# A change to a kernel

A Trainium2 kernel in raw Bass. Each change is traced through the code before it is run; then its result is given, and at the end why.

## The inputs

From the reference program:

~~~python
kernel_name = 'mk_xattn_seq_d2_seqx_r4_7daf2f'
~~~

The reference program's inputs, by name, type and shape:

~~~text
x: float32 [8, 256, 512]
ctx_2048: float32 [8, 256, 512]
mask_1x1xSxS2_fc1: float32 [1, 1, 256, 256]
mask_Bx1xSxS2_ff1: float32 [8, 1, 256, 256]
mask_Bx1x2048_bf1: bool [8, 1, 512]
L0_xattn_ln1_s: float32 [512]
L0_xattn_ln1_b: float32 [512]
L0_xattn_w_qkv: float32 [512, 1536]
L0_xattn_b_qkv: float32 [1536]
L0_xattn_w_ao: float32 [512, 512]
L0_xattn_b_ao: float32 [512]
L0_xattn_ln2_s: float32 [512]
L0_xattn_ln2_b: float32 [512]
L0_xattn_w_q: float32 [512, 512]
L0_xattn_b_q: float32 [512]
L0_xattn_w_kv: float32 [512, 1024]
L0_xattn_b_kv: float32 [1024]
L0_xattn_w_co: float32 [512, 512]
L0_xattn_b_co: float32 [512]
L0_xattn_ln3_s: float32 [512]
L0_xattn_ln3_b: float32 [512]
L0_xattn_w1: float32 [512, 2048]
L0_xattn_b1: float32 [2048]
L0_xattn_w2: float32 [2048, 512]
L0_xattn_b2: float32 [512]
L1_xattn_Wq: float32 [256, 256]
L1_xattn_bq: float32 [256]
L1_xattn_Wk: float32 [256, 256]
L1_xattn_bk: float32 [256]
L1_xattn_Wv: float32 [256, 256]
L1_xattn_bv: float32 [256]
~~~

## The kernel

This version passes the check below. Parts that the changes do not touch are left out, as marked.

~~~python
import concourse.bass as bass
from concourse import mybir
from contextlib import ExitStack
F32 = mybir.dt.float32
F32R = mybir.dt.float32r
U8 = mybir.dt.uint8
ALU = mybir.AluOpType
ACT = mybir.ActivationFunctionType
AX = mybir.AxisListType
P = 128
B, S, H = 8, 256, 512
NT = S // P
KT = H // P
# ... lines 14 to 19 left out
class SbufMap:
    def __init__(self, nc, prefix, offset=SB_BASE):
        self.nc, self.prefix, self.offset, self.where = nc, prefix, offset, {}
    def __call__(self, n, shape, dtype=F32, at=None):
# ... lines 24 to 26 left out
        start = self.offset if at is None else at
        t = self.nc.alloc_sbuf_tensor_at(f"{self.prefix}_{n}", shape, dtype, offset=start)
        self.where[n] = start
        self.offset = max(self.offset, (start + size + 31) // 32 * 32)
        return t
def counted_to(engine, value):
    return value if isinstance(value, int) else engine.to_reg(value)
class Semaphores:
    def __init__(self, nc):
        self.nc, self.all = nc, []
    def __call__(self, n):
        self.all.append(self.nc.alloc_semaphore(n))
        return self.all[-1]
    def free(self):
        self.nc.clear_and_free_semaphores(self.all)
class Section:
    pass
def attention(nc, take_sem, x_in, x_mid, x_out, context, masks, w_qkv, w_out, bias_qk, bias_v, bias_o,
              ln_s, ln_b):
    name = "attn"
    G = 2 * B
    NQK = 8
    PAIRS = NH // 2
    GROUPS = NH // HPG
# ... lines 51 to 56 stand in the diff
    with ExitStack() as ctx:
        sb = SbufMap(nc, name)
        def pb(n, shape):
            return ctx.enter_context(nc.psum_tensor(f"{name}_{n}", shape, F32))
        def sem(n):
            return take_sem(f"{name}_{n}")
        w_raw = sb("w_raw", [P, KT, 3 * H])
        w_lo = sb("w_lo", [P, KT, 3 * H], F32R, at=sb.where["w_raw"])
        wo_raw = sb("wo_raw", [P, KT, H])
        wo_lo = sb("wo_lo", [P, KT, H], F32R, at=sb.where["wo_raw"])
        w_hi = sb("w_hi", [P, KT, 3 * H], F32R)
        wo_hi = sb("wo_hi", [P, KT, H], F32R)
        bqk = [sb(f"bqk{i}", [P, NQK]) for i in range(2)]
        lns = [sb(f"lns{i}", [P, KT]) for i in range(2)]
        lnb = [sb(f"lnb{i}", [P, KT]) for i in range(2)]
        bv_row = sb("bv_row", [P, H])
        bo_row = sb("bo_row", [P, H])
        ident = sb("ident", [P, P])
        neg_half = sb("neg_half", [P, NT])
        x_ln = sb("x_ln", [P, NT, H])
        x_res = sb("x_res", [P, NT, H])
        stats = sb("stats", [P, NT, 6])
        mean_var = sb("mean_var", [P, NT, 2])
        rstd = sb("rstd", [P, NT])
        y_hi = sb("y_hi", [P, KT, S], F32R)
        y_lo = sb("y_lo", [P, KT, S], F32R)
        c_nat = sb("c_nat", [P, NT, H])
        c_hi = sb("c_hi", [P, KT, S], F32R)
        c_lo = sb("c_lo", [P, KT, S], F32R)
        qk_hi = sb("qk_hi", [P, NQK, S], F32R)
        qk_lo = sb("qk_lo", [P, NQK, S], F32R)
# ... lines 88 to 103 left out
        y = x_ln[:, :, :].rearrange("p j d -> p (j d)").rearrange("p (k s) -> p k s", k=KT)
# ... lines 105 to 121 left out
        z_made, turned, y_made = sem("z_made"), sem("turned"), sem("y_made")
        y_hi_made, y_lo_made = sem("y_hi_made"), sem("y_lo_made")
        qk_summed, qk_hi_made, qk_lo_made = sem("qk_summed"), sem("qk_hi_made"), sem("qk_lo_made")
        stacked = [sem(f"stacked{i}") for i in range(2)]
        k_stacked = [sem(f"k_stacked{i}") for i in range(2)]
        v_summed, v_made = sem("v_summed"), sem("v_made")
# ... lines 128 to 134 left out
        def w_src(a, c):
            src = w_qkv[a][:, c * H:c * H + H] if c < 3 else w_out[a]
            return src.rearrange("(k p) n -> p k n", p=P)
# ... lines 138 to 142 left out
            return DMA * (HALF_DMAS + STACK_DMAS * g)
        def stack_half(engine, half, kind, done):
            n = 2 * (2 * half + kind)
            dst = (q_stack, k_stack)[kind]
            blocks = ((qk_hi, qk_lo, qk_hi), (qk_hi, qk_hi, qk_lo))[kind]
            for r, src in enumerate(blocks):
                for i in range(HPG):
                    engine.dma_start(
                        dst[HD * r:HD * r + HD, 8 * half + i:8 * half + 8:HPG, :].bitcast(F32),
                        src[HD * i:HD * i + HD, n:n + 2, :].bitcast(F32)
                    ).then_inc(done, DMA)
    def sync(sp, mlp):
        def load_x(g, kind):
            src = x_mid[g - B] if kind else x_in[g]
            sp.dma_start(x_ln[:, :, :], rows(src)).then_inc(x_loaded, DMA)
        def load_res(g, kind):
            src = x_mid[g - B] if kind else x_in[g]
            sp.dma_start(x_res[:, :, :], rows(src)).then_inc(res_loaded, DMA)
        def store(g, kind):
            sp.wait_ge(x_made, NT * g + NT)
            dst = x_out[g - B] if kind else x_mid[g]
            sp.dma_start(rows(dst), x_res[:, :, :]).then_inc(stored, DMA)
        def load_c(g):
            sp.dma_start(c_nat[:, :, :], rows(context[g - B])).then_inc(c_loaded, DMA)
# ... lines 167 to 180 stand in the diff
        for c in range(4):
            sp.dma_start(w_part(w_raw, wo_raw, c), w_src(0, c)).then_inc(w_loaded[0][c], DMA)
            if c == 0:
                sp.dma_start(bqk[0][:, :], bias_qk[0]).then_inc(bqk_loaded, DMA)
            if c == 2:
                sp.dma_start(bv_row[:, :], bias_v[0].broadcast_to([P, H])).then_inc(rows_loaded[0], DMA)
                sp.dma_start(bo_row[:, :], bias_o[0].broadcast_to([P, H])).then_inc(rows_loaded[0], DMA)
                load_res(0, 0)
                load_mask(masks[0][0])
        sp.wait_ge(y_lo_made, 1)
        load_x(1, 0)
        for half in range(2):
            sp.wait_ge(qk_lo_made, 4 * half + 2)
            stack_half(sp, half, 0, stacked[half])
        for a, d in ((lns[1], ln_s[1]), (lnb[1], ln_b[1])):
            sp.dma_start(a[:, :], d).then_inc(ln_loaded, DMA)
        sp.dma_start(bqk[1][:, :], bias_qk[1]).then_inc(bqk_loaded, DMA)
        def step(g, kinds, first=False, last=False, more=True):
            if more:
                if kinds[2]:
                    if kinds[1]:
                        sp.wait_ge(c_turned, 2 * (g + 2 - B))
                    load_c(g + 2)
                if kinds[1]:
                    sp.wait_ge(c_lo_made, g + 2 - B)
                else:
# ... lines 207 to 219 stand in the diff
        step(0, (0, 0, 0), first=True)
        with sp.Fori(1, B - 2) as g:
            step(g, (0, 0, 0))
        step(B - 2, (0, 0, 1))
        step(B - 1, (0, 1, 1))
        step(B, (1, 1, 1))
        with sp.Fori(B + 1, G - 2) as g:
            step(g, (1, 1, 1))
        mlp.load_constants(sp)
        mlp.load_x(sp, 0)
        step(G - 2, (1, 1, 1), more=False)
        step(G - 1, (1, 1, 1), last=True, more=False)
        sp.wait_ge(scored, PAIRS * G)
        mlp.load_w(sp, 4)
        mlp.load_w(sp, 5)
        mlp.load_x(sp, 1)
        sp.wait_ge(o_summed, NT * G)
        mlp.load_w(sp, 6)
        mlp.load_w(sp, 7)
        mlp.load_res(sp, 0)
        store(G - 1, 1)
        sp.wait_ge(stored, DMA * G)
    def gpsimd(pool, mlp):
        nc.gpsimd.memset(ident[:, :], 0.0).then_inc(ident_made, 1)
# ... lines 244 to 248 left out
        def make_rstd(g):
            n_mv_made = counted_to(pool, NT * g + NT)
            n_z_made = counted_to(pool, NT * g)
# ... lines 252 to 260 left out
        def round_y(g, first=False):
            n_y_made = counted_to(pool, KT * g + KT)
            n_v_summed = counted_to(pool, NT * g)
# ... lines 264 to 269 left out
        def round_c(g):
            n_c_copied = counted_to(pool, 2 * (g - B) + 2)
            n_v_summed = counted_to(pool, NT * g)
# ... lines 273 to 282 left out
        def round_cx(g, first=False):
            n_cx_made = counted_to(pool, GROUPS * g + GROUPS)
            n_o_summed = counted_to(pool, NT * g)
# ... lines 286 to 291 left out
        def load_w(c):
            if c < 2:
                pool.wait_ge(qk_summed, NQK * (B - 1) + 6 + 2 * c)
# ... lines 295 to 299 left out
        def load_rows():
            pool.wait_ge(v_made, NT * B)
# ... lines 302 to 307 left out
        stack_half(nc.gpsimd, 0, 1, k_stacked[0])
# ... lines 309 to 312 left out
        stack_half(nc.gpsimd, 1, 1, k_stacked[1])
# ... lines 314 to 327 left out
        step(0, first=True)
# ... lines 329 to 333 left out
        step(B - 1, True)
        load_rows()
        step(B, True)
        with pool.Fori(B + 1, G - 2) as g:
            step(g, True)
        round_y(G - 1)
        round_cx(G - 3)
        round_c(G - 1)
        mlp.make_rstd(pool, 0)
        bias_res(G - 2)
        pool.wait_ge(v_summed, NT * G)
        mlp.load_w(nc.gpsimd, 0)
        mlp.load_w(nc.gpsimd, 1)
        mlp.load_w(nc.gpsimd, 2)
        pool.wait_ge(stacked[0], stacked_by(G - 1))
        pool.wait_ge(stacked[1], stacked_by(G - 1))
        mlp.load_w(nc.gpsimd, 3)
        mlp.round_y(pool, 0, 0)
        round_cx(G - 2)
        bias_res(G - 1)
        mlp.round_g(pool, 0, 0)
        round_cx(G - 1)
    def scalar(act, mlp):
        def round_w(a, c):
# ... lines 358 to 367 stand in the diff
        def copy_c(g):
            act.wait_ge(y_lo_made, g + 1)
            for i in range(2):
                act.wait_ge(c_turned, 2 * (g - B) + i + 1)
                nc.scalar.activation(y[:, 2 * i:2 * i + 2, :], ps_p4[:, 2 * i:2 * i + 2, :],
                                     ACT.Copy).then_inc(c_copied, 1)
        def round_qk(g, c, a, first=False):
            kind, tiles = CHUNKS[c]
            for i, t in enumerate(tiles):
                n = 2 * c + i
                act.wait_ge(qk_summed, NQK * g + n + 1)
                if i == 0 and c % 2 == 0 and not first:
                    act.wait_ge(stacked[c // 2], stacked_by(g - 1))
                col = 4 * kind + t
                nc.scalar.activation(qk_hi[:, n, :], ps_p[:, i, 0:S], ACT.Identity,
                                     bias=bqk[a][:, col:col + 1]).then_inc(qk_hi_made, 1)
        def exps(g, u, first=False):
            if u % 2 == 0 and not (first and u < 4):
                act.wait_ge(recip_made, GROUPS * g + u // 2 - 1)
            for i in range(4):
                h, t = i // 2, i % 2
                act.wait_ge(masked, 4 * (PAIRS * g + u) + i + 1)
                col = 2 * (u % 2) + h
                nc.scalar.activation(sc[:, u % NS, h, t, :], sc[:, u % NS, h, t, :], ACT.Exp,
                                     bias=neg_max[:, u % NS, h, t:t + 1], scale=-1.0,
                                     accum_out=sums[:, (u // 2) % 2, t, col:col + 1]
                                     ).then_inc(exped, 1)
        def copy_probs(g, u, first=False):
            grp = u // 2
            if u % 2 == 0 and not (first and grp < 2):
                act.wait_ge(pv_summed, GROUPS * g + grp - 1)
            act.wait_ge(probs_turned, 2 * (PAIRS * g + u) + 2)
            nc.scalar.activation(probs_t[:, grp % 2, 2 * (u % 2):2 * (u % 2) + 2, :, :],
                                 ps_t[:, :, :, :], ACT.Copy).then_inc(probs_made, 1)
        def copy_recip(g, grp):
            act.wait_ge(recip_turned, GROUPS * g + grp + 1)
            if not (isinstance(g, int) and g == 0 and grp == 0):
                act.wait_ge(cx_made, GROUPS * g + grp)
            nc.scalar.activation(recip_t[:, :], ps_r[:, 0:S], ACT.Copy).then_inc(recip_copied, 1)
        act.wait_ge(ln_loaded, 2 * DMA)
        round_w(0, 0)
        scale_y(0, 0)
        round_w(0, 1)
        act.wait_ge(bqk_loaded, DMA)
        round_qk(0, 0, 0, True)
        round_w(0, 2)
        for c in range(1, 4):
            round_qk(0, c, 0, True)
        round_w(0, 3)
# ... lines 417 to 424 stand in the diff
                    copy_probs(g - 1, PAIRS - 2 + u)
                exps(g, u, first)
                if u in (0, 2) and not first:
# ... lines 428 to 440 stand in the diff
                if last and u >= 4:
                    mlp.round_w(act, u - 4)
        step(0, 0, 0, first=True)
        with act.Fori(1, B - 1) as g:
            step(g, 0, 0)
        act.wait_ge(ln_loaded, 4 * DMA)
        act.wait_ge(bqk_loaded, 2 * DMA)
        step(B - 1, 0, 1, reload=True)
        step(B, 1, 1)
        round_w(1, 3)
        with act.Fori(B + 1, G - 1) as g:
            step(g, 1, 1)
        step(G - 1, 1, 1, last=True)
        copy_probs(G - 1, PAIRS - 2)
        copy_recip(G - 1, GROUPS - 2)
        mlp.gelus(act, 0, 0)
        copy_probs(G - 1, PAIRS - 1)
        copy_recip(G - 1, GROUPS - 1)
    def vector(dve, mlp):
        def split_w(a, c):
            dve.wait_ge(w_hi_made, 4 * a + c + 1)
            nc.vector.tensor_tensor(w_part(w_lo, wo_lo, c), w_part(w_raw, wo_raw, c),
                                    w_part(w_hi, wo_hi, c).bitcast(F32), ALU.subtract
                                    ).then_inc(w_lo_made, 1)
        def norm_stats(g):
            dve.wait_ge(x_loaded, DMA * g + DMA)
            for j in range(NT):
                nc.vector.bn_stats(stats[:, j, :], x_ln[:, j, :]).then_inc(stats_made, 1)
            for j in range(NT):
                n_stats_made = counted_to(dve, NT * g + j + 1)
# ... lines 471 to 473 left out
        def normalise(g):
            dve.wait_ge(rstd_made, g + 1)
            for j in range(NT):
                nc.vector.tensor_scalar(x_ln[:, j, :], x_ln[:, j, :], mean_var[:, j, 0:1],
# ... lines 478 to 487 left out
        def split_qk(g, c, a):
            kind, tiles = CHUNKS[c]
            for i, t in enumerate(tiles):
                n = 2 * c + i
                dve.wait_ge(qk_hi_made, NQK * g + n + 1)
# ... lines 493 to 497 left out
        def bias_v_rows(g, par, j, first=False):
# ... lines 499 to 501 left out
            nc.vector.tensor_tensor(v[:, par, j, :], ps_p[:, j, :], bv_row[:, :], ALU.add
                                    ).then_inc(v_made, 1)
        def make_mask(n, scored_before):
            dve.wait_ge(mask_loaded, DMA * n + DMA)
            if scored_before is not None:
# ... lines 507 to 511 left out
        def mask_scores(g, u, first=False, a=0):
# ... lines 513 to 525 left out
            n_multiplied = counted_to(dve, PAIRS * g + u + 1)
# ... lines 527 to 544 left out
        def scale_cx(g, grp, first=False):
# ... lines 546 to 556 left out
            dve.wait_ge(res_biased, g + 1)
            for j in range(NT):
                dve.wait_ge(o_summed, NT * g + j + 1)
                nc.vector.tensor_tensor(x_res[:, j, :], ps_p[:, j, :], x_res[:, j, :], ALU.add
                                        ).then_inc(x_made, 1)
        norm_stats(0)
        normalise(0)
        split_w(0, 0)
        split_y(0)
        split_w(0, 1)
        dve.wait_ge(bqk_loaded, DMA)
        split_qk(0, 0, 0)
        split_w(0, 2)
        for c in range(1, 4):
            split_qk(0, c, 0)
        norm_stats(1)
        normalise(1)
        dve.wait_ge(rows_loaded[0], 2 * DMA)
        make_mask(0, None)
        split_w(0, 3)
        def step(g, par, a, next_a, first=False, last=False, more=True, second=False, reload=False):
            for u in range(PAIRS):
                mask_scores(g, u, first, a)
                if u < NT:
# ... lines 581 to 587 stand in the diff
                if u in (3, 5, 7):
                    recips(g, (u - 3) // 2)
                if u in (1, 3) and not first:
# ... lines 591 to 599 stand in the diff
                if u == 4 and not first:
                    split_cx(g - 1)
                if u == 4 and next_a and not last:
# ... lines 603 to 609 stand in the diff
                if last and u == 3:
                    mlp.split_y(dve, 0, 0)
                if last and u >= 4:
                    mlp.split_w(dve, u - 4)
                if isinstance(g, int) and g == G - 2 and u == 6:
                    mlp.norm_stats(dve, 0)
                if isinstance(g, int) and g == G - 2 and u == 7:
                    mlp.normalise(dve, 0)
            if next_a and not last:
                make_mask(g + 2 - B, g + 1)
        step(0, 0, 0, 0, first=True)
        step(1, 1, 0, 0, second=True)
        with dve.Fori(1, B // 2 - 1) as i:
            step(2 * i, 0, 0, 0)
            step(2 * i + 1, 1, 0, 0)
        step(B - 2, 0, 0, 0)
        dve.wait_ge(bqk_loaded, 2 * DMA)
        step(B - 1, 1, 0, 1, reload=True)
        step(B, 0, 1, 1)
        split_w(1, 3)
        step(B + 1, 1, 1, 1)
        with dve.Fori(B // 2 + 1, B - 1) as i:
            step(2 * i, 0, 1, 1)
            step(2 * i + 1, 1, 1, 1)
        step(G - 2, 0, 1, 1, more=False)
        step(G - 1, 1, 1, 1, last=True, more=False)
        scale_cx(G - 1, GROUPS - 2)
        recips(G - 1, GROUPS - 1)
        mlp.split_g(dve, 0, 0)
        scale_cx(G - 1, GROUPS - 1)
        split_cx(G - 1)
        mlp.split_w(dve, 4)
        mlp.split_g(dve, 0, 1)
        add_res(G - 1)
    def tensor(pe, mlp):
        def passes(out, lhs, rhs, l_slice, r_slice, steps, done):
            n = 0
            for k in range(steps):
                for a, w in ((0, 0), (1, 0), (0, 1)):
                    ins = nc.tensor.matmul(out, l_slice(lhs[a], k), r_slice(rhs[w], k),
# ... lines 650 to 657 stand in the diff
                    for j in range(NT):
# ... lines 659 to 669 stand in the diff
        def project_qk(g, c, a, after_o=None):
            kind, tiles = CHUNKS[c]
            src = (c_hi, c_lo) if a and kind else (y_hi, y_lo)
            if c < 2:
                pe.wait_ge(w_lo_made, 4 * a + kind + 1)
            if c == 0:
                pe.wait_ge(y_lo_made, g + 1)
            if c == 1 and a:
                pe.wait_ge(c_lo_made, g + 1 - B)
            for i, t in enumerate(tiles):
                if c == 0 and a:
                    pe.wait_ge(c_copied, 2 * (g - B) + i + 1)
                if c == 2 and after_o is not None:
                    pe.wait_ge(x_made, NT * after_o + i + 1)
                if c > 0:
                    pe.wait_ge(qk_lo_made, NQK * g + 2 * c - 1 + i)
                col = (4 * kind + t) * P
                passes(ps_p[:, i, 0:S], (w_hi, w_lo), src, lambda w, k: w[:, k, col:col + P],
                       lambda a, k: a[:, k, :], KT, qk_summed)
        def project_v(g, a, j):
            src = (c_hi, c_lo) if a else (y_hi, y_lo)
            pe.wait_ge(w_lo_made, 4 * a + 3)
            pe.wait_ge(qk_lo_made, NQK * g + NQK - 1 + j)
            passes(ps_p[:, j, :], src, (w_hi, w_lo), lambda a, k: a[:, k, j * P:j * P + P],
                   lambda w, k: w[:, k, 2 * H:3 * H], KT, v_summed)
        def project_o(g, a, j, left=None):
            if j == 0:
                pe.wait_ge(w_lo_made, 4 * a + 4)
                pe.wait_ge(cx_lo_made, g + 1)
            if left is not None:
                pe.wait_ge(qk_lo_made, left + j)
            passes(ps_p[:, j, :], (cx_hi, cx_lo), (wo_hi, wo_lo),
                   lambda a, k: a[:, k, j * P:j * P + P], lambda w, k: w[:, k, :],
                   KT, o_summed)
        def scores(g, u, first=False):
            if u % 4 == 0:
                pe.wait_ge(stacked[u // 4], stacked_by(g))
# ... lines 707 to 716 left out
        def turn_probs(g, u, first=False):
# ... lines 718 to 721 left out
                for k in range(NT):
                    for t in range(NT):
                        ins = nc.tensor.transpose(ps_t[:, h, k, t * P:t * P + P],
                                                  sc[:, u % NS, h, t, k * P:k * P + P],
                                                  ident[:, :])
                ins.then_inc(probs_turned, 1)
        def weigh_v(g, grp, par, first=False):
            pe.wait_ge(recip_spread, GROUPS * g + grp + 1)
            if not (first and grp == 0):
                pe.wait_ge(recip_copied, GROUPS * g + grp)
            for t in range(NT):
                ins = nc.tensor.transpose(ps_r[:, t * P:t * P + P],
                                          recip_b[:, t, :, :].rearrange("p h d -> p (h d)"),
                                          ident[:, :])
            ins.then_inc(recip_turned, 1)
            pe.wait_ge(probs_made, PAIRS * g + 2 * grp + 2)
            if grp == 0:
                pe.wait_ge(v_made, NT * g + NT)
            if not (first and grp == 0):
                pe.wait_ge(cx_made, GROUPS * g + grp)
            for k in range(NT):
                for h in range(HPG):
                    ins = nc.tensor.matmul(
                        ps_c[HD * h:HD * h + HD, 0:S],
# ... lines 746 to 761 stand in the diff
                    turn_probs(g - 1, PAIRS - 2 + u)
                if u in (0, 2) and not first:
# ... lines 764 to 781 stand in the diff
            step(2 * i + 1, 1, 0, 0, 0)
            step(2 * i + 2, 0, 0, 0, 0)
        step(B - 1, 1, 0, 1, 0)
        step(B, 0, 1, 1, 0)
        with pe.Fori(B // 2, B - 1) as i:
            step(2 * i + 1, 1, 1, 1, 1)
            step(2 * i + 2, 0, 1, 1, 1)
        step(G - 1, 1, 1, 1, 1, last=True)
        turn_probs(G - 1, PAIRS - 2)
        weigh_v(G - 1, GROUPS - 2, 1)
        pe.wait_ge(multiplied, PAIRS * G)
        mlp.hidden(pe, 0, 0, 0)
        turn_probs(G - 1, PAIRS - 1)
        mlp.hidden(pe, 0, 1, 0)
        weigh_v(G - 1, GROUPS - 1, 1)
        mlp.hidden(pe, 0, 2, 0)
        pe.wait_ge(x_made, NT * (G - 1))
        for j in range(NT):
            project_o(G - 1, 1, j)
    self.sync, self.gpsimd, self.scalar, self.vector, self.tensor = sync, gpsimd, scalar, vector, tensor
    self.steps, self.pairs, self.groups, self.nt, self.where = G, PAIRS, GROUPS, NT, sb.where
    self.end = sb.offset
    self.ident, self.neg_half, self.ident_made = ident, neg_half, ident_made
    self.v_summed, self.v_made, self.c_turned, self.c_lo_made = v_summed, v_made, c_turned, c_lo_made
    self.stacked, self.all_stacked = stacked, stacked_by(G - 1)
# ... lines 807 to 810 left out
def mlp_section(nc, take_sem, attn, x_in, x_out, w1, w2, b1, b2, ln_s, ln_b):
# ... lines 812 to 818 left out
    KB8 = 4 * KT * H
# ... lines 820 to 822 left out
    with ExitStack() as ctx:
# ... lines 824 to 832 left out
        w_raw = [sb(f"w_raw{c}", [P, KT, H], at=lo_at[c]) for c in range(WCHUNKS)]
        w_lo = [sb(f"w_lo{c}", [P, KT, H], F32R, at=lo_at[c]) for c in range(WCHUNKS)]
        w_hi = [sb(f"w_hi{c}", [P, KT, H], F32R, at=hi_at[c]) for c in range(WCHUNKS)]
        g_hi = sb("g_hi", [P, RING, 2, S], F32R, at=at["k_stack"])
        g_lo = sb("g_lo", [P, RING, 2, S], F32R, at=at["k_stack"] + KB8)
        y_hi = [sb("y_hi0", [P, KT, S], F32R, at=at["y_hi"]), sb("y_hi1", [P, KT, S], F32R, at=at["c_hi"])]
        y_lo = [sb("y_lo0", [P, KT, S], F32R, at=at["y_lo"]), sb("y_lo1", [P, KT, S], F32R, at=at["c_lo"])]
        y = sb("y", [P, KT, S], at=at["x_ln"])
        x_ln = sb("x_ln", [P, NT, H], at=at["c_nat"])
# ... lines 842 to 845 left out
        lns = sb("lns", [P, KT])
        lnb = sb("lnb", [P, KT])
# ... lines 848 to 853 left out
        ps_x = pb("ps_x", [P, KT, S])
# ... lines 855 to 860 left out
        z_made, turned, y_made = sem("z_made"), sem("turned"), sem("y_made")
# ... lines 862 to 870 left out
    def load_x(sp, b):
        if isinstance(b, int) and b == 0:
            sp.wait_ge(attn.c_turned, 2 * B)
        else:
            sp.wait_ge(turned, 2 * b)
        sp.dma_start(x_ln[:, :, :], x_in[b].rearrange("(j p) d -> p j d", p=P)).then_inc(x_loaded, DMA)
# ... lines 877 to 880 left out
    def load_w(engine, c):
        src = w1[:, c * H:c * H + H] if c < 4 else w2[(c - 4) * H:(c - 3) * H, :]
        engine.dma_start(w_raw[c][:, :, :], src.rearrange("(k p) n -> p k n", p=P)).then_inc(w_loaded[c], DMA)
# ... lines 884 to 886 left out
    def sync(sp, style):
        sp.wait_ge(attn.v_made, NT * attn.steps)
        sp.dma_start(b2_row[:, :], b2.broadcast_to([P, H])).then_inc(b2_loaded, DMA)
        def step(b, first=False, last=False):
# ... lines 891 to 896 left out
        step(0, first=True)
# ... lines 898 to 906 left out
    def make_rstd(pool, b):
        n_mv_made = counted_to(pool, NT * b + NT)
        n_z_made = counted_to(pool, NT * b)
# ... lines 910 to 916 left out
    def round_y(pool, b, par, early=False):
        n_y_made = counted_to(pool, KT * b + KT)
        n_h_summed = counted_to(pool, M * (b - 1))
# ... lines 920 to 927 left out
    def round_g(pool, b, m):
        n_g_made = counted_to(pool, 2 * (M * b + m) + 2)
        n_o_added = counted_to(pool, M * b + m - RING + 1)
# ... lines 931 to 939 left out
        def step(b, par, first=False, last=False):
# ... lines 941 to 958 left out
        step(0, 0, first=True)
# ... lines 960 to 973 left out
    def scale_y(act, b):
        if isinstance(b, int) and b == 0:
            act.wait_ge(consts_loaded, DMA * NCONST)
            act.wait_ge(attn.c_lo_made, B)
        for k in range(KT):
            if k % 2 == 0:
                act.wait_ge(turned, 2 * b + k // 2 + 1)
            if k == 0 and not (isinstance(b, int) and b == 0):
                act.wait_ge(y_lo_made, b)
            nc.scalar.activation(y[:, k, :], ps_x[:, k, :], ACT.Identity,
                                 bias=lnb[:, k:k + 1], scale=lns[:, k:k + 1]).then_inc(y_made, 1)
# ... lines 985 to 993 left out
    def scalar(act, style):
        def step(b, first=False, last=False):
            for m in range(M):
# ... lines 997 to 1000 left out
                if m == 5 and not last:
                    scale_y(act, b + 1)
# ... lines 1003 to 1006 left out
        step(0, first=True)
# ... lines 1008 to 1014 left out
    def norm_stats(dve, b):
        dve.wait_ge(x_loaded, DMA * b + DMA)
        for j in range(NT):
            nc.vector.bn_stats(stats[:, j, :], x_ln[:, j, :]).then_inc(stats_made, 1)
        for j in range(NT):
            n_stats_made = counted_to(dve, NT * b + j + 1)
# ... lines 1021 to 1023 left out
    def normalise(dve, b):
        dve.wait_ge(rstd_made, b + 1)
        for j in range(NT):
            nc.vector.tensor_scalar(x_ln[:, j, :], x_ln[:, j, :], mean_var[:, j, 0:1], rstd[:, j:j + 1],
# ... lines 1028 to 1043 left out
        def step(b, par, first=False, last=False):
# ... lines 1045 to 1064 left out
        step(0, 0, first=True)
# ... lines 1066 to 1072 left out
    def turn_x(pe, b):
        pe.wait_ge(z_made, NT * b + NT)
        for i in range(2):
            for k in (2 * i, 2 * i + 1):
                for j in range(NT):
                    ins = nc.tensor.transpose(ps_x[:, k, j * P:j * P + P],
                                              x_ln[:, j, k * P:k * P + P], ident[:, :])
            ins.then_inc(turned, 1)
    def hidden(pe, b, m, par):
        first = isinstance(b, int) and b == 0
# ... lines 1083 to 1089 left out
        for i in range(2):
            col = (2 * (m % 2) + i) * P
            n = 0
            for k in range(KT):
                for w, a in ((w_hi, y_hi), (w_lo, y_hi), (w_hi, y_lo)):
                    ins = nc.tensor.matmul(ps_h[:, m % 2, i, :], w[c][:, k, col:col + P], a[par][:, k, :],
                                           start=(n == 0), stop=(n == 3 * KT - 1))
                    n += 1
        ins.then_inc(h_summed, 1)
    def output(pe, b, m, par, early=False):
# ... lines 1100 to 1102 left out
        for j in range(NT):
            n = 0
            for i in range(2):
                c, k = 4 + (2 * m + i) // KT, (2 * m + i) % KT
# ... lines 1107 to 1112 left out
    def tensor(pe, style):
        def step(b, par, first=False, second=False, last=False):
            for m in range(M):
# ... lines 1116 to 1123 left out
                if m == 4 and not last:
                    pe.wait_ge(y_made, KT * b + KT)
                    if first:
                        pe.wait_ge(attn.x_made, NT * attn.steps)
                    turn_x(pe, b + 1)
# ... lines 1129 to 1133 left out
        step(0, 0, first=True)
# ... lines 1135 to 1147 left out
    self.round_w, self.scale_y, self.gelus = round_w, scale_y, gelus
    self.split_w, self.norm_stats, self.normalise = split_w, norm_stats, normalise
    self.split_y, self.split_g = split_y, split_g
    self.turn_x, self.hidden, self.y_made = turn_x, hidden, y_made
    self.h_summed, self.turned, self.m_all = h_summed, turned, M
# ... lines 1153 to 1155 left out
def style_inputs(nc, take_sem, attn, mlp, x_in, context, keep, wq, wk, wv, b_stack, bv):
# ... lines 1157 to 1169 left out
    self.qk_rows = nc.dram_tensor(f"{name}_qk_rows", [2, 2, P, 3, T], F32).ap()
# ... lines 1171 to 1207 left out
    v_made, vv_made = sem("v_made"), sem("vv_made")
# ... lines 1209 to 1211 left out
    def load(sp):
# ... lines 1213 to 1225 left out
        sp.wait_ge(mlp.turned, 2 * B)
        sp.dma_start(c_raw[:, :, :], context[0].rearrange("(j p) d -> p j d", p=P)).then_inc(c_loaded, DMA)
    def rows(sp):
# ... lines 1229 to 1240 left out
        for t in range(2):
            for kind in range(2):
                src = self.qk_rows[kind, t].rearrange("p r t -> (p r) t").rearrange(
                    "(j e x) t -> e x j t", e=2, x=3 * D)
                for e in range(2):
                    sp.dma_start((q_stack, k_stack)[kind][64 * e:64 * e + 3 * D, 0, 4 * t:4 * t + 4, :]
                                 .bitcast(F32), src[e]).then_inc(placed, DMA)
# ... lines 1248 to 1269 left out
    def square_v(pool):
        pool.wait_ge(v_made, 2)
# ... lines 1272 to 1279 left out
        kind, t = "qk".index(ORDER[n][0]), int(ORDER[n][1])
# ... lines 1281 to 1306 left out
        kind, t = "qk".index(ORDER[n][0]), int(ORDER[n][1])
# ... lines 1308 to 1313 left out
    def bias_v(dve, i):
        dve.wait_ge(projected, 5 + i)
        nc.vector.tensor_tensor(
            vv[:, 0, 2 * i:2 * i + 2, :, :, 0].rearrange("p t h d -> p t (h d)"),
            bank(4 + i).rearrange("p (t c) -> p t c", t=2),
            self.bv_row[:, :].unsqueeze(1).to_broadcast([P, 2, C]), ALU.add).then_inc(v_made, 1)
    def project(pe, n):
        kind, t = "qk".index(ORDER[n][0]), int(ORDER[n][1])
        if n == 0:
            pe.wait_ge(mlp.y_made, KT * B)
# ... lines 1324 to 1371 left out
def style_phase(nc, made, x_in, context, keep, out, minus_lo):
# ... lines 1373 to 1391 left out
    MAXES = {6: 1, 14: 0}
# ... lines 1393 to 1406 left out
    def turn(b, key):
        if isinstance(b, int) and b < 0:
            return PRE[key]
        return len(PRE) + len(MID) * b + (LAST if isinstance(b, int) and b == B - 1 else MID)[key]
    def half_of(b, key):
        if isinstance(b, int):
            return turn(b, key) % 2
        return (len(PRE) + MID[key]) % 2
    with ExitStack() as ctx:
# ... lines 1416 to 1476 left out
        stacked = [sem(f"stacked{i}") for i in range(2)]
# ... lines 1478 to 1498 left out
        with nc.Block() as block:
            @block.sync
            def _(sp):
                def load_xc(b, kind):
                    if not (isinstance(b, int) and b < 2):
                        n_split = counted_to(sp, 2 * (b - 2) + kind + 1)
# ... lines 1505 to 1509 left out
                def write_rows(b, t, kind):
                    n_read = counted_to(sp, turn(b, "qk"[kind] + str(t)) + 1)
                    n_stacked = counted_to(sp, 4 * DMA * b)
                    sp.wait_ge(ident_made, 1)
                    sp.wait_ge(turn_read, n_read)
                    if not (isinstance(b, int) and b < 1):
                        sp.wait_ge(stacked[t], n_stacked)
# ... lines 1517 to 1522 left out
                def place_rows(b, par, t, kind):
                    n_rows = counted_to(sp, 2 * DMA * (2 * b + t + 1))
                    n_rescored = counted_to(sp, PAIRS * (b - 1) + 16 * (t + 1))
# ... lines 1526 to 1531 left out
                    for e in range(2):
                        sp.dma_start((q_stack, k_stack)[kind][64 * e:64 * e + 3 * D, 1 - par,
                                                              4 * t:4 * t + 4, :].bitcast(F32), rows[e]
                                     ).then_inc(stacked[t], DMA)
                def place_mask(b, par):
                    n_key_made = counted_to(sp, b + 1)
                    n_rescored = counted_to(sp, PAIRS * b)
# ... lines 1539 to 1547 left out
                def place_max(b, par, half):
                    n = b + 1 - half
                    p = par if half else 1 - par
                    n_written = counted_to(sp, DMA * (2 * n + half + 1))
                    n_max_made = counted_to(sp, 2 * n + half + 1)
                    n_placed = counted_to(sp, 2 * DMA * n)
                    sp.wait_ge(ident_made, 1)
                    sp.wait_ge(max_made, n_max_made)
                    if not (isinstance(n, int) and n < 1):
                        sp.wait_ge(max_placed[half], n_placed)
                    sp.dma_start(max_rows[half], max_row[:, :].bitcast(F32)).then_inc(max_written, DMA)
                    sp.wait_ge(max_written, n_written)
                    for e in range(2):
                        row = 64 * e + K_SCORE
                        sp.dma_start(q_stack[row:row + 2, p, 4 * half:4 * half + 4, :].bitcast(F32),
                                     max_rows[half, HT * e:HT * e + HT, :].rearrange("(j l) t -> l j t", l=2)
                                     ).then_inc(max_placed[half], DMA)
                def move_moments(b, g):
                    n_raw_copied = counted_to(sp, GROUPS * b + g + 1)
                    n_scaled = counted_to(sp, 2 * b)
# ... lines 1568 to 1638 left out
            def _(pool):
# ... lines 1640 to 1650 left out
                def round_xc(b, i, first=False):
                    n_xc_loaded = counted_to(pool, DMA * b)
                    if not first:
                        n_turns = counted_to(pool, turn(b - 2, ("q1", "v1")[i]) + 1)
# ... lines 1655 to 1661 left out
                def square_v(b, par):
                    n_turns = counted_to(pool, turn(b - 1, "v1") + 1)
# ... lines 1664 to 1667 left out
                def keep_x(b, first=False):
                    n_keep_b_loaded = counted_to(pool, DMA * (b + 1))
                    n_recips_made = counted_to(pool, b)
# ... lines 1671 to 1682 left out
                def instance_stats(b):
# ... lines 1684 to 1694 left out
                    n_small_made = counted_to(pool, SMALL * b + 4)
# ... lines 1696 to 1734 left out
            def _(act):
                def round_qk(b, key):
                    kind, t = "qk".index(key[0]), int(key[1])
                    act.wait_ge(turn_filled, turn(b, key) + 1)
# ... lines 1739 to 1743 left out
                def copy_max(b, s):
                    act.wait_ge(turn_filled, turn(b, (s, "max")) + 1)
# ... lines 1746 to 1868 left out
            def _(dve):
# ... lines 1870 to 1887 left out
                def bias_v_rows(b, par, key):
# ... lines 1889 to 1891 left out
                    dve.wait_ge(turn_filled, turn(b, key) + 1)
# ... lines 1893 to 1896 left out
                def maxima(b, s, i):
# ... lines 1898 to 1900 left out
                    dve.wait_ge(turn_filled, turn(b, key) + 1)
                    if m % 8 == 0 and i == 0:
                        done = 2 * n + m // 8
                        if not (isinstance(done, int) and done < 1):
                            dve.wait_ge(mx2_made, done)
# ... lines 1906 to 1908 left out
                def double_max(b, s):
                    half = MAXES[s + 1]
                    dve.wait_ge(turn_read, turn(b, (s, "s1")) + 1)
                    if not (isinstance(b, int) and b < 0):
                        before = turn(b, (LAG, "max")) if half == 0 else turn(b - 1, (STEPS - 2, "max"))
# ... lines 1914 to 1918 left out
                def split_max(b, s):
                    half = MAXES[s]
                    n = 2 * (b + 1 - half) + half
# ... lines 1922 to 2069 left out
            def _(pe):
                def wait_half(b, key):
                    n = turn(b, key) - 1
# ... lines 2073 to 2100 left out
                def score_pair(b, par, s, i):
# ... lines 2102 to 2105 left out
                    if m % 8 == 0 and i == 0:
                        if not (isinstance(n, int) and n < 1):
                            pe.wait_ge(stacked[m // 8], 4 * DMA * n)
# ... lines 2109 to 2117 left out
                def turn_max(b, s):
                    half = MAXES[s]
                    pe.wait_ge(mx2_made, 2 * (b + 1 - half) + half + 1)
# ... lines 2121 to 2139 left out
                def weigh(b, hg, i, is_sum, par, first=False):
                    g, half = hg // 2, hg % 2
                    if not is_sum:
                        pe.wait_ge(exped, PAIRS * b + 4 * hg + 3 + i)
                    if i == 0 and not is_sum:
                        if hg == 0 and not first:
                            pe.wait_ge(vv_made, b)
                        if half == 0 and not (first and g == 0):
# ... lines 2148 to 2150 left out
                    for h in range(4):
                        lhs = place[:, g, :] if is_sum else (
                            vv[:, par, 2 * half + i, 4 * g + h, :, :].rearrange("p d e -> p (d e)"))
                        ins = nc.tensor.matmul((ps_m, ps_d)[is_sum][2 * D * h:2 * D * h + 2 * D, :],
                                               lhs, probs[:, hg % 2, h, i, :],
                                               start=(half == 0 and i == 0 and (g == 0 or not is_sum)),
                                               stop=(half == 1 and i == 1 and (g == GROUPS - 1 or not is_sum)))
                    if i == 1 and half == 1 and not is_sum:
# ... lines 2159 to 2243 left out
    for kind, b in enumerate((l1["bq"], l1["bk"])):
# ... lines 2245 to 2283 left out
~~~

## The check

Each version is built for the chip and then run in the instruction-level simulator with its race detector on. The run must end, and the outputs must be finite and agree with the reference within bounds. A version can fail by a data race, a semaphore race, a deadlock, NaN or inf, wrong values, a read of memory that it has not written, or a refusal by the build. The simulator fills memory that was never written with NaN and refuses most reads of bytes that still belong to an earlier tile.

## Change 1, to the kernel above

~~~diff
--- before.py
+++ after.py
@@ -51,6 +51,7 @@
     STACK_DMAS = 2 * 3 * HPG
     HALF_DMAS = 3 * HPG
     QK_SLOTS = (4, 5, 6, 7)
+    EARLY = (4, 5, 7)
     CHUNKS = [(0, (0, 1)), (1, (0, 1)), (0, (2, 3)), (1, (2, 3))]
     NS = 4
     self = Section()
@@ -167,14 +168,13 @@
         def load_mask(src):
             sp.dma_start(mask_raw[:, :, :], src.rearrange("(j p) k -> p j k", p=P)
                          ).then_inc(mask_loaded, DMA)
-        def stack(half, g):
-            n_qk_lo_made = counted_to(sp, NQK * g + 4 * half + 4)
+        def stack(half, kind, g):
+            n_qk_lo_made = counted_to(sp, NQK * g + 4 * half + 2 * kind + 2)
             n_scored = counted_to(sp, PAIRS * (g - 1) + 4 * half + 4)
             sp.wait_ge(ident_made, 1)
             sp.wait_ge(qk_lo_made, n_qk_lo_made)
             sp.wait_ge(scored, n_scored)
-            for kind in range(2):
-                stack_half(sp, half, kind, stacked[half])
+            stack_half(sp, half, kind, stacked[half])
         load_x(0, 0)
         sp.dma_start(lns[0][:, :], ln_s[0]).then_inc(ln_loaded, DMA)
         sp.dma_start(lnb[0][:, :], ln_b[0]).then_inc(ln_loaded, DMA)
@@ -207,13 +207,17 @@
                     sp.wait_ge(y_lo_made, g + 2)
                 load_x(g + 2, kinds[2])
             if not last:
-                stack(0, g + 1)
+                stack(0, 0, g + 1)
+                stack(0, 1, g + 1)
+                stack(1, 0, g + 1)
             if not first:
                 store(g - 1, (int(g > B) if isinstance(g, int) else kinds[0]))
+            if not last:
+                stack(1, 1, g + 1)
+            if not first:
                 sp.wait_ge(stored, DMA * g)
                 load_res(g, kinds[0])
             if not last:
-                stack(1, g + 1)
                 if more and kinds[2]:
                     sp.wait_ge(mask_made, g + 3 - B)
                     load_mask(masks[1][g + 2 - B])
@@ -358,10 +362,10 @@
             act.wait_ge(w_loaded[a][c], DMA)
             nc.scalar.activation(w_part(w_hi, wo_hi, c), w_part(w_raw, wo_raw, c), ACT.Copy
                                  ).then_inc(w_hi_made, 1)
-        def scale_y(g, kind):
-            for k in range(KT):
-                if k == 0:
-                    act.wait_ge(turned, 2 * g + 2)
+        def scale_y(g, kind, half=None):
+            for k in range(KT) if half is None else range(2 * half, 2 * half + 2):
+                if k % 2 == 0:
+                    act.wait_ge(turned, 2 * g + 1 + k // 2)
                 nc.scalar.activation(y[:, k, :], ps_p4[:, k, :], ACT.Identity,
                                      bias=lnb[kind][:, k:k + 1], scale=lns[kind][:, k:k + 1]
                                      ).then_inc(y_made, 1)
@@ -417,8 +421,10 @@
         act.wait_ge(w_lo_made, 4)
         def step(g, a, next_a, first=False, last=False, reload=False):
             for u in range(PAIRS):
-                if u in QK_SLOTS[1::2] and not last:
+                if u in EARLY and not last:
                     round_qk(g + 1, u - QK_SLOTS[0], next_a)
+                if u == 2 and not last:
+                    scale_y(g + 1, next_a, 1)
                 if u >= 2:
                     copy_probs(g, u - 2, first)
                 elif not first:
@@ -428,13 +434,13 @@
                     copy_recip(g - 1, GROUPS - 2 + u // 2)
                 if u in (4, 6):
                     copy_recip(g, (u - 4) // 2)
-                if u == 2 and not last:
-                    scale_y(g + 1, next_a)
+                if u == 1 and not last:
+                    scale_y(g + 1, next_a, 0)
                 if u == 3 and next_a and not last:
                     copy_c(g + 1)
                 if reload and u in (0, 1, 4):
                     round_w(1, min(u, 2))
-                if u in QK_SLOTS[0::2] and not last:
+                if u == 6 and not last:
                     round_qk(g + 1, u - QK_SLOTS[0], next_a)
                 if last and u == 2:
                     mlp.scale_y(act, 0)
@@ -581,7 +587,7 @@
                     if u == 0 and isinstance(g, int) and g == B:
                         dve.wait_ge(rows_loaded[1], 2 * DMA)
                     bias_v_rows(g, par, u, first or second)
-                if u in QK_SLOTS[1::2] and not last:
+                if u in EARLY and not last:
                     split_qk(g + 1, u - QK_SLOTS[0], next_a)
                 if u == 1 and not first:
                     recips(g - 1, GROUPS - 1)
@@ -591,9 +597,9 @@
                     scale_cx(g - 1, GROUPS - 2 + u // 2, False)
                 if u in (5, 7):
                     scale_cx(g, (u - 5) // 2, first)
-                if u == 1 and not first and not last:
+                if u == 0 and not first and not last:
                     normalise(g + 1)
-                if u == 3 and not last:
+                if u == 2 and not last:
                     split_y(g + 1)
                 if reload and u in (1, 2, 5):
                     split_w(1, min(u - 1, 2))
@@ -603,7 +609,7 @@
                     split_c(g + 1)
                 if u == 6 and not first:
                     add_res(g - 1)
-                if u in QK_SLOTS[0::2] and not last:
+                if u == 6 and not last:
                     split_qk(g + 1, u - QK_SLOTS[0], next_a)
                 if more and u == 7:
                     norm_stats(g + 2)
@@ -650,8 +656,8 @@
                                            start=(n == 0), stop=(n == 3 * steps - 1))
                     n += 1
             ins.then_inc(done, 1)
-        def turn(src, done, left=None):
-            for i in range(2):
+        def turn(src, done, left=None, halves=(0, 1)):
+            for i in halves:
                 if left is not None:
                     pe.wait_ge(left[0], left[1] + i * left[2])
                 for k in (2 * i, 2 * i + 1):
@@ -659,11 +665,11 @@
                         ins = nc.tensor.transpose(ps_p4[:, k, j * P:j * P + P],
                                                   src[:, j, k * P:k * P + P], ident[:, :])
                 ins.then_inc(done, 1)
-        def turn_x(g, first=False):
+        def turn_x(g, halves, first=False):
             if first:
                 pe.wait_ge(ident_made, 3)
             pe.wait_ge(z_made, NT * g + NT)
-            turn(x_ln, turned, None if first else (v_made, NT * g - 1, 1))
+            turn(x_ln, turned, None if first else (v_made, NT * g - 1, 1), halves)
         def turn_c(g):
             pe.wait_ge(c_loaded, DMA * (g - B) + DMA)
             turn(c_nat, c_turned, (y_made, KT * g + 2, 2))
@@ -746,16 +752,22 @@
                         v[:, par, k, (HPG * grp + h) * HD:(HPG * grp + h) * HD + HD],
                         probs_t[:, grp % 2, h, k, :], start=(k == 0), stop=(k == NT - 1))
             ins.then_inc(pv_summed, 1)
-        turn_x(0, True)
+        turn_x(0, (0, 1), True)
         for c in range(4):
             project_qk(0, c, 0)
         def step(g, par, a, next_a, o_a, first=False, last=False):
             for u in range(PAIRS):
                 scores(g, u, first)
-                if u in QK_SLOTS[1::2] and not last:
+                if u in EARLY and not last:
                     project_qk(g + 1, u - QK_SLOTS[0], next_a)
                 if u < NT:
                     project_v(g, a, u)
+                if u == 6 and not first:
+                    project_o(g - 1, o_a, 1, None if last else NQK * g + NQK + 3)
+                if u == 2 and not last:
+                    turn_x(g + 1, (1,))
+                if u == 3 and next_a and not last:
+                    turn_c(g + 1)
                 if u >= 2:
                     turn_probs(g, u - 2, first)
                 elif not first:
@@ -764,18 +776,16 @@
                     weigh_v(g - 1, GROUPS - 2 + u // 2, 1 - par)
                 if u in (4, 6):
                     weigh_v(g, (u - 4) // 2, par, first)
-                if u == 2 and not last:
-                    turn_x(g + 1)
+                if u == 1 and not last:
+                    turn_x(g + 1, (0,))
                 if u == 2 and last:
                     pe.wait_ge(v_made, NT * G)
                     mlp.turn_x(pe, 0)
-                if u == 3 and next_a and not last:
-                    turn_c(g + 1)
-                if u in (5, 6) and not first:
-                    if u == 5 and last:
+                if u == 5 and not first:
+                    if last:
                         pe.wait_ge(mlp.y_made, KT)
-                    project_o(g - 1, o_a, u - 5, None if last else NQK * g + NQK + 3)
-                if u in QK_SLOTS[0::2] and not last:
+                    project_o(g - 1, o_a, 0, None if last else NQK * g + NQK + 3)
+                if u == 6 and not last:
                     project_qk(g + 1, u - QK_SLOTS[0], next_a, None if first else g - 1)
         step(0, 0, 0, 0, 0, first=True)
         with pe.Fori(0, (B - 2) // 2) as i:
~~~

### Trace

1. The diff, hunk by hunk.
 - `EARLY = (4, 5, 7)` is a new tuple of steps.
 - SP `stack` is split by `kind`: waits on `qk_lo_made` and `scored`, DMAs into `q_stack`/`k_stack`, increments of `stacked[half]`.
 - SP `step`: `stack(1, 1, g + 1)` moves behind the store of `g - 1`, and `load_res` comes after it.
 - ACT `scale_y` takes `half` and waits on `turned` per half. It reads `ps_p4[:, k, :]` and writes `y[:, k, :]`.
 - ACT `step`: `round_qk` at u = 4, 5, 7 early and 6 late; `scale_y` half 0 at u=1, half 1 at u=2.
 - DVE `step`: the same slots for `split_qk`; `normalise` at u=0, `split_y` at u=2.
 - PE `turn`/`turn_x` take `halves`. `turn_x` half 0 runs at u=1 and half 1 at u=2; `turn_c` and `project_o(…, 1)` move ahead of `turn_probs`.

2. Stacking by kind. `CHUNKS` puts q tiles 0,1 at n=0,1, k tiles 0,1 at n=2,3, then q at 4,5 and k at 6,7. `stack_half` reads `n = 2 * (2 * half + kind)`, n+1. The new wait `NQK * g + 4 * half + 2 * kind + 2` gives, for g=1: 10, 12, 14, 16. Those are exactly the counts after n = 1, 3, 5, 7. The destination reuse wait is still `PAIRS * (g - 1) + 4 * half + 4`, so for g=1 it is 4 and 8. The reads and the overwrite are both covered.

3. Can a wait on `stacked[half]` be met by a mixture of q and k DMAs? Both kinds now issue at different times, 12 DMAs each. PE waits `stacked_by(g)`, which is 16*(12 + 24g), the full total. Increments for g+1 come only after `scored` passes for that half in g, hence after PE's wait. ACT's wait at `stacked_by(g - 1)` precedes `qk_hi_made` of g, which leads to the next `qk_lo_made`. The full count is the one that the Trainium skill's DMA page calls landed. This closes.

4. Could SP now block in a cycle? For g=3, `stack(1, 0, 4)` needs `qk_lo_made` 38, made by `split_qk` at DVE u=6, and `scored` 32, made by PE at u=7. `store(2, …)` needs `x_made` 6, from `add_res(2)` at DVE u=6. `stack(1, 1, 4)` needs 40, from u=7. PE, ACT and DVE reach those points from `stacked` counts that were already issued for g=3. `load_res(3)` feeds the residual that `add_res(3)` uses in step 4. No cycle shows in the printed lines.

5. PSUM halves. `ps_p4[:, 0:2, :]` is 2*256*4 = 2048 bytes, and `ps_p4[:, 2:4, :]` another 2048. With `turn(…, (v_made, NT * g - 1, 1), halves)` called for g+1, half 0 waits `v_made` 2g+1 and half 1 waits 2g+2. For g=0 those are 1 and 2, made by `bias_v_rows` at DVE u=0 and u=1. At PE u=1, half 0 follows `project_v(g, a, 1)`, which waits on no later event. The banks drain before reuse, and ACT's half 0 read needs `turned` 2g+3 while PE may write the other half. Clean so far.

6. Now the destination of `scale_y`. The line `y = x_ln[:, :, :].rearrange("p j d -> p (j d)").rearrange("p (k s) -> p k s", k=KT)` makes `y` a view of the bytes of `x_ln`. With KT=4, S=256, H=512, `y[:, 0, :]` is flat elements 0..255 and `y[:, 1, :]` is 256..511. Those are `x_ln[:, 0, 0:256]` and `x_ln[:, 0, 256:512]`. `y[:, 2:4, :]` is `x_ln[:, 1, :]`.

7. Which transposes read those bytes? `turn` half 0 reads `src[:, j, k * P:k * P + P]` for k=0,1 and j=0,1: columns 0..255 of both rows. Half 1 reads columns 256..511 of both rows, including `x_ln[:, 0, 256:512]`. So `y[:, 1, :]` overlies an input of half 1. The old `if k == 0: act.wait_ge(turned, 2 * g + 2)` held every write until both halves had been read.

8. First trip, g=0. PE runs `turn_x(0, (0, 1), True)`; half 0 gives `turned` 1, half 1 gives 2. ACT runs `scale_y(0, 0)` with `half=None`: at k=0 it waits `2*0 + 1 + 0` = 1, then writes `y[:, 0, :]`, then k=1 with no wait writes elements 256..511. The wait for 2 comes only at k=2. Does another wait order ACT behind half 1? Before it ACT has `ln_loaded`, `w_loaded[0][0]` and `turned >= 1`, none raised by half 1. On PE, half 1 waits for nothing from ACT, since `left` is None. The read and write of `x_ln[:, 0, 256:512]` are unordered.

9. Middle trip, g=3 building 4. PE does half 0 at u=1 and raises `turned` to 9. ACT at u=1 calls `scale_y(4, …, 0)`, waits 8+1 = 9, and writes `x_ln[:, 0, :]`. PE reads half 1 at u=2 behind `scores(3, 2)`, `project_v` work and `v_made` 8; it never waits on `y_made`. Here the overwrite tends to come before the read, so transposes for k=2,3, j=0 may take scaled values of k=1: wrong data as well. The last trip, building G-1 = 15, is the same with waits 31 and 32.

10. Does k=0 or the second half share the fault? `y[:, 0, :]` overlies only columns 0..255 of row 0, already read by half 0. `y[:, 2:4, :]` waits for 2g+2, after every read. Only k=1 is exposed.

11. Remaining places. `turn_c` still waits `y_made` KT*g+2 and +4, matching halves. `split_y` and `load_x` keep their `y_hi`/`y_lo_made` ordering in the printed lines. `project_o(…, 1)` at u=6 precedes `project_qk` c=2, whose wait on `x_made` per tile stands.

12. Weighing. The unordered pair of step 8 exists on every schedule from the very first transposes, ahead of the numerical damage of step 9, which would show only at the output comparison. The forecast is a data race on SBUF `x_ln`/`y` between the half 1 transposes on PE and the ACT write of `y[:, 1, :]`.

Verdict before the run: it fails with a data race (chance of passing: 3 in 100).

### Result

The version failed with a data race.

~~~text
RaceCondition: Single-core race (core 0)
WRITE(attn_x_ln_65) without proper synchronization with prior op READ(attn_x_ln_65) which is PE instruction #5, but this WRITE is only synchronized with PE instructions through #4.
Prior Instruction I-5360 :  PE Matmult out=[dt.float32@attn_ps_p_set+512:[[1024, 128], [1, 128]]] in=[dt.float32@attn_ident_63_set:[[128, 128], [1, 128]], dt.float32@attn_x_ln_65_set+256:[[1024, 128], [1, 128]]] start_tensor_calc=True stop_tensor_calc=True is_transpose=True tile_size=(128, 128) tile_position=(0, 0) 
Current Instruction I-1518 : ACT Activation out=[dt.float32@attn_x_ln_65_set+256:[[1024, 128], [1, 256]]] in=[dt.float32@attn_ps_p_set+256:[[1024, 128], [1, 256]], dt.float32@attn_lnb0_59_set+1:[[4, 128], [1, 1]], dt.float32@attn_lns0_57_set+1:[[4, 128], [1, 1]], 0] func=ActivationFunctionType.Identity  update:S[attn_y_made]++1
~~~

## Trying a fix

Step 8 found this. The write at `x_ln` offset 256, with `lns0` column 1, is k=1 of `scale_y(0, 0)`; PE #5 is half 1's first transpose, and #4 ends half 0. So k=1 needs `2 * g + 2`; it moves to the second call, behind half 1.

~~~diff
--- before.py
+++ after.py
@@ -364,7 +364,7 @@
                                  ).then_inc(w_hi_made, 1)
         def scale_y(g, kind, half=None):
-            for k in range(KT) if half is None else range(2 * half, 2 * half + 2):
-                if k % 2 == 0:
-                    act.wait_ge(turned, 2 * g + 1 + k // 2)
+            for k in range(KT) if half is None else (range(1), range(1, KT))[half]:
+                if k < 2:
+                    act.wait_ge(turned, 2 * g + 1 + k)
                 nc.scalar.activation(y[:, k, :], ps_p4[:, k, :], ACT.Identity,
                                      bias=lnb[kind][:, k:k + 1], scale=lns[kind][:, k:k + 1]
~~~

The write of `y[:, 0, :]` touches only columns that half 0 has read; k=1 to 3 now follow both halves. `y_made` still rises in k order, so `turn_c` keeps its counts. At u=2 PE issues half 1 before `turn_probs`, so the wait should not close a cycle. The remaining risk is a second fault in the moved `split_y`, `normalise` or stacking, which rest partly on left-out lines. Chance of passing: 83 in 100.

The patched version passed the check.

The run confirms that the race is gone and that no second fault shows in the simulator; the patched version was not run on a chip. The patch cures the fault and adds no order beyond it: k=2 and k=3 already waited for half 1, whose output they read. It gives up k=1's early slot at u=1; k=0 keeps its own. The cause rests on printed lines alone; the forecast's second-fault risk rested partly on left-out lines, as it said.

## Why change 1 failed

An in-place write through a rearranged view has to be ordered after every read of the old values in the bytes it covers, not only after the data it takes in is ready. Before the change, `if k == 0:` with `act.wait_ge(turned, 2 * g + 2)` held all four writes behind both halves. The Trainium skill's architecture page calls unsynchronised concurrent access to the same memory a real hazard. The result on a chip could be wrong: in the steady steps ACT may write at u=1 what PE reads at u=2, giving wrong transposes (not run).

The trace in hindsight. Steps 6 to 8 decided it: the alias, the columns of each half, and the wait that stops short of the second half. Step 10 marks out the repair, since it leaves k=1 alone exposed. Recounted and holding: the counts of steps 2, 4 and 9. The factors 16, 12 and 24 in step 3, and the 8 pairs behind the 32 of step 4, use constants whose lines are left out. Step 9's "tends to come before the read" is a timing guess, not run. Step 1 misnames one move: `stack(1, 1, g + 1)` stood behind the store before the change too; what moves is `stack(1, 0, g + 1)`, now ahead of the store, and `load_res`, now behind `stack(1, 1, g + 1)`. Step 11's word on `split_y` is not shown by the printed lines, since its body is left out. The pass of the patched version, which keeps the split stacking, the early slots, both halves of `turn_x` and the new places of `turn_c` and `project_o(…, 1)`, settles the doubts of steps 3, 4 and 11 for the simulator only.

To carry over. When a wait is split by halves and the output is a rearranged alias of the input, list which input bytes each remaining half still reads, since a half by columns need not match a half by flat position.
